# A change to a kernel

A Trainium2 kernel in raw Bass. Each change is traced through the code before it is run; then its result is given, and at the end why.

## The inputs

From the reference program:

~~~python
kernel_name = 'mk_dlrm_tower_d1_rec_r8_3bea3f'
~~~

The reference program's inputs, by name, type and shape:

~~~text
r_dense_features: float32 [2048, 128]
ids: int32 [2048, 26]
tbl_0: float32 [12500, 128]
tbl_1: float32 [125000, 128]
tbl_2: float32 [1250, 128]
tbl_3: float32 [12500, 128]
tbl_4: float32 [12500, 128]
tbl_5: float32 [12500, 128]
tbl_6: float32 [1250, 128]
tbl_7: float32 [12500, 128]
tbl_8: float32 [1250, 128]
tbl_9: float32 [12500, 128]
tbl_10: float32 [1000, 128]
tbl_11: float32 [1250, 128]
tbl_12: float32 [12500, 128]
tbl_13: float32 [1250, 128]
tbl_14: float32 [1000, 128]
tbl_15: float32 [1250, 128]
tbl_16: float32 [12500, 128]
tbl_17: float32 [1000, 128]
tbl_18: float32 [1000, 128]
tbl_19: float32 [1000, 128]
tbl_20: float32 [1000, 128]
tbl_21: float32 [1250, 128]
tbl_22: float32 [1250, 128]
tbl_23: float32 [1250, 128]
tbl_24: float32 [1000, 128]
tbl_25: float32 [1000, 128]
W_top1: float32 [607, 512]
b_top1: float32 [512]
W_top2: float32 [512, 256]
b_top2: float32 [256]
W_top3: float32 [256, 1]
~~~

## The kernel

This version passes the check below.

~~~python
import numpy as np
import concourse.bass as bass
import concourse.mybir as mybir
from contextlib import ExitStack
FP32 = mybir.dt.float32
FP32R = mybir.dt.float32r
INT32 = mybir.dt.int32
UINT32 = mybir.dt.uint32
ALU = mybir.AluOpType
ACT = mybir.ActivationFunctionType
BATCH, D = 2048, 128
TABLE_ROWS = [12500, 125000, 1250, 12500, 12500, 12500, 1250, 12500, 1250, 12500, 1000, 1250, 12500,
              1250, 1000, 1250, 12500, 1000, 1000, 1000, 1000, 1250, 1250, 1250, 1000, 1000]
N_TABLES = len(TABLE_ROWS)
HID1, HID2 = 512, 256
ONEHOT_ROWS = 1000
ONEHOT = [f for f in range(N_TABLES) if TABLE_ROWS[f] == ONEHOT_ROWS][:7]
GATHERED = [f for f in range(N_TABLES) if f not in ONEHOT]
NO, NG = len(ONEHOT), len(GATHERED)
F = 1 + N_TABLES
ORDER = [0] + [1 + f for f in GATHERED] + [1 + f for f in ONEHOT]
TILE = 128
TILES = BATCH // TILE
SC = 4
SUPERS = TILES // SC
SCB = SC * TILE
S4 = 4
GRP = TILE // S4
KROWS = 125
KT = ONEHOT_ROWS // KROWS
HALF = F // 2
JEXT = F + HALF
PI = 9
NP3 = F // PI
PAIRS = PI * HALF
TRF = 4
NTR = -(-NG // TRF)
GPB = 4
NGR = GRP // GPB
RING = 4
def dlrm_tower(nc, dense_t, idx_rows, ids_onehot, tables, w_dense, w_pairs, b1, w2, b2, w3, out):
    ctx = ExitStack()
    with ctx:
        def sb(name, shape, dt=FP32):
            return ctx.enter_context(nc.sbuf_tensor(name, shape, dt))
        def ps(name, shape):
            return ctx.enter_context(nc.psum_tensor(name, shape, FP32))
        def sem(name):
            return ctx.enter_context(nc.semaphore(name))
        rows = sb("rows", [128, SC, NG, D])
        idx_all = sb("idx_all", [128, TILES * NG], INT32)
        idx = sb("idx", [128, SC, NG], INT32)
        feat = sb("feat", [128, 2, GRP, S4, F])
        picked = sb("picked", [128, NO, SCB])
        tab_hi = sb("tab_hi", [KROWS, NO, KT, D], FP32R)
        tab_lo = sb("tab_lo", [KROWS, NO, KT, D], FP32R)
        ids_bc = sb("ids_bc", [KROWS, NO, SCB], INT32)
        onehot = sb("onehot", [KROWS, RING, SCB], FP32R)
        row_int = sb("row_int", [KROWS, KT], INT32)
        row_no = sb("row_no", [KROWS, KT])
        gram = sb("gram", [S4 * F, S4 * F, GRP])
        pairs = sb("pairs", [PAIRS, 2, NP3, TILE])
        dense = sb("dense", [128, BATCH])
        wd = feat[:, 1].rearrange("p g s f -> p (g s f)")[:, 0:2 * HID1].rearrange("p (h n) -> p h n", h=2)
        wds = sb("wds", [128, HID1])
        wp = sb("wp", [PAIRS, NP3, HID1])
        w2s = sb("w2s", [128, HID1 // 128, HID2])
        w3s = sb("w3s", [128, HID2 // 128])
        b1s = sb("b1s", [128, HID1 // 128])
        b2s = sb("b2s", [128, HID2 // 128])
        h1 = sb("h1", [128, HID1 // 128, TILE])
        h2 = sb("h2", [128, HID2 // 128, TILE])
        y = sb("y", [1, BATCH])
        ident = sb("ident", [128, 128])
        scratch = [nc.dram_tensor(f"gram_scratch{p}", [S4, (F + 1) * JEXT * GRP], FP32, kind="Internal").ap()
                   for p in range(2)]
        ps_tr = ps("ps_tr", [128, 2, 512])
        ps_gr = ps("ps_gr", [128, 2, 512])
        ps_oh = ps("ps_oh", [128, 2, 512])
        ps_l1 = ps("ps_l1", [128, 512])
        ps_l2 = ps("ps_l2", [128, 512])
        idx_in = sem("idx_in")
        tile_begun = sem("tile_begun")
        idx_set = sem("idx_set")
        rows_in = [sem(f"rows_in{t}") for t in range(SC)]
        tab_in = [sem(f"tab_in{n}") for n in range(4)]
        tab_h = sem("tab_h")
        tab_l = sem("tab_l")
        ids_in = sem("ids_in")
        w_in = sem("w_in")
        dense_in = sem("dense_in")
        rowno_i = sem("rowno_i")
        rowno_f = sem("rowno_f")
        ident0 = sem("ident0")
        ident1 = sem("ident1")
        wds_ok = sem("wds_ok")
        oh_set = sem("oh_set")
        oh_used = sem("oh_used")
        pick_sb = sem("pick_sb")
        tr_ps = sem("tr_ps")
        tr_sb = [sem("tr_sb_act"), sem("tr_sb_dve")]
        side = sem("side")
        gr_ps = sem("gr_ps")
        gr_sb = [sem("gr_sb_act"), sem("gr_sb_dve")]
        scr_in = sem("scr_in")
        pairs_in = [sem("pairs_in0"), sem("pairs_in1")]
        l1_ps = sem("l1_ps")
        l1_sb = sem("l1_sb")
        l2_ps = sem("l2_ps")
        l2_sb = sem("l2_sb")
        l3_ps = sem("l3_ps")
        y_sb = sem("y_sb")
        y_out = sem("y_out")
        W_IN = 16 * 6
        SCRW = 16 * 2 * S4
        PRW = 16 * NP3 * S4
        def fills(par, n):
            return (n + 1 - par) // 2
        def tr_copy(t, j):
            n = min(TRF, NG - TRF * j)
            f0 = 1 + TRF * j
            return (feat[:, t % 2, :, :, f0:f0 + n].rearrange("d g s f -> d f s g"),
                    ps_tr[:, (NTR * t + j) % 2, 0:n * TILE].rearrange("d (f s g) -> d f s g", f=n, s=S4))
        def gr_copy(q):
            return (gram[:, :, GPB * q:GPB * q + GPB],
                    ps_gr[0:S4 * F, q % 2, 0:GPB * S4 * F].rearrange("p (g c) -> p c g", g=GPB))
        block = ctx.enter_context(nc.Block())
        @block.sync
        def _(sp):
            def load_ids(k):
                sp.dma_start(ids_bc[:], ids_onehot[:, bass.ds(k * SCB, SCB)].unsqueeze(0)
                             .to_broadcast([KROWS, NO, SCB])).then_inc(ids_in, 16)
            sp.dma_start(idx_all[:], idx_rows).then_inc(idx_in, 16)
            load_ids(0)
            for n in range(NO):
                if n >= 4:
                    sp.wait_ge(tab_l, n - 3)
                sp.dma_start(rows[0:KROWS, 2 + n % 2, 8 * (n // 2 % 2):8 * (n // 2 % 2) + 8, :],
                             tables[ONEHOT[n]].rearrange("(p k) d -> p k d", k=KT)).then_inc(tab_in[n % 4], 16)
            sp.dma_start(dense[:], dense_t).then_inc(dense_in, 16)
            def superchunk(k, first, last):
                for t in range(SC):
                    tile = SC * k + t
                    n_gram = sp.compute_val(NGR // 2 * (tile + 1))
                    n_back = sp.compute_val(PRW * (2 * k + t // 2))
                    n_scratch = sp.compute_val(SCRW * (tile + 1))
                    n_layer1 = None if first and t < 2 else sp.compute_val(tile - 1)
                    if t == SC - 1 and not last:
                        sp.wait_ge(oh_set, NO * KT * (k + 1))
                        load_ids(k + 1)
                    sp.wait_ge(gr_sb[0], n_gram)
                    sp.wait_ge(gr_sb[1], n_gram)
                    if not (first and t < 2):
                        sp.wait_ge(l1_ps, n_layer1)
                        sp.wait_ge(pairs_in[t % 2], n_back)
                    for s in range(S4):
                        block_s = gram[F * s:F * s + F, F * s:F * s + F, :]
                        to = scratch[t % 2][s, 0:F * JEXT * GRP].rearrange("(i j g) -> i j g", i=F, j=JEXT)
                        sp.dma_start(to[:, 0:F, :], block_s).then_inc(scr_in, 16)
                        sp.dma_start(to[F - HALF:F, F:JEXT, :],
                                     gram[F * s + F - HALF:F * s + F, F * s:F * s + HALF, :]).then_inc(scr_in, 16)
                    sp.wait_ge(scr_in, n_scratch)
                    for a in range(NP3):
                        for s in range(S4):
                            at = (a * PI * (JEXT + 1) + 1) * GRP
                            skew = scratch[t % 2][s, at:at + PI * (JEXT + 1) * GRP].rearrange(
                                "(i k g) -> i k g", i=PI, k=JEXT + 1)[:, 0:HALF, :]
                            sp.dma_start(pairs[:, t % 2, a, GRP * s:GRP * s + GRP], skew).then_inc(pairs_in[t % 2], 16)
            superchunk(0, True, False)
            with sp.Fori(1, SUPERS - 1) as k:
                superchunk(k, False, False)
            superchunk(SUPERS - 1, False, True)
            sp.wait_ge(y_sb, TILES)
            sp.dma_start(out.rearrange("b o -> o b"), y[:]).then_inc(y_out, 16)
            sp.wait_ge(y_out, 16)
        @block.gpsimd
        def _(pool):
            def superchunk(k, first):
                for t in range(SC):
                    tile = SC * k + t
                    if not first:
                        pool.wait_ge(tr_ps, NTR * (tile - SC + 1))
                    nc.gpsimd.tensor_copy(idx[:, t, :], idx_all[:, bass.ds(tile * NG, NG)]).then_inc(idx_set, 1)
                    pool.wait_ge(idx_set, tile + 1)
                    pool.sem_inc(tile_begun, 1)
                    if first and t == 2:
                        pool.wait_ge(tab_l, NO)
                    for n, f in enumerate(GATHERED):
                        pool.indirect_dma_start(
                            out=rows[:, t, n, :], out_offset=None, in_=tables[f],
                            in_offset=bass.IndirectOffsetOnAxis(ap=idx[:, t, n:n + 1].bitcast(UINT32), axis=0),
                        ).then_inc(rows_in[t], 16)
            nc.gpsimd.iota(row_int[:], pattern=[[1, KT]], base=0, channel_multiplier=KT).then_inc(rowno_i, 1)
            nc.gpsimd.memset(ident[:], 0.0).then_inc(ident0, 1)
            pool.wait_ge(ident0, 1)
            nc.gpsimd.affine_select(out=ident[:], in_=ident[:], compare_op=ALU.not_equal, fill=1.0, base=0,
                                    pattern=[[-1, 128]], channel_multiplier=1).then_inc(ident1, 1)
            pool.wait_ge(idx_in, 16)
            superchunk(0, True)
            with pool.Fori(1, SUPERS) as k:
                superchunk(k, False)
        @block.scalar
        def _(act):
            act.dma_start(wd, w_dense.rearrange("(h p) n -> p h n", h=2)).then_inc(w_in, 16)
            act.dma_start(wp[:], w_pairs.rearrange("(a p) n -> p a n", a=NP3)).then_inc(w_in, 16)
            act.dma_start(w2s[:], w2.rearrange("(c p) n -> p c n", p=128)).then_inc(w_in, 16)
            with nc.allow_non_contiguous_dma(reason="a few columns"):
                act.dma_start(w3s[:], w3.rearrange("(c p) o -> p (c o)", p=128)).then_inc(w_in, 16)
                act.dma_start(b1s[:], b1.rearrange("(c p) -> p c", p=128)).then_inc(w_in, 16)
                act.dma_start(b2s[:], b2.rearrange("(c p) -> p c", p=128)).then_inc(w_in, 16)
            for n in range(NO):
                act.wait_ge(tab_in[n % 4], 16 * (n // 4 + 1))
                act.copy(tab_hi[:, n], rows[0:KROWS, 2 + n % 2, 8 * (n // 2 % 2):8 * (n // 2 % 2) + 8, :]).then_inc(tab_h, 1)
            act.wait_ge(w_in, W_IN)
            def pick_out(k, first):
                for n in range(NO):
                    act.wait_ge(oh_used, KT * (NO * k + n + 1))
                    if n == 0 and not first:
                        act.wait_ge(side, 2 * SC * k)
                    act.copy(picked[:, n, :], ps_oh[:, n % 2, :]).then_inc(pick_sb, 1)
            def relu1(tile):
                for c in range(HID1 // 128):
                    if c == 0:
                        act.wait_ge(l1_ps, tile + 1)
                    act.activation(h1[:, c, :], ps_l1[:, c * TILE:(c + 1) * TILE], ACT.Relu,
                                   bias=b1s[:, c:c + 1]).then_inc(l1_sb, 1)
            def superchunk(k, first):
                pick_out(k, first)
                for t in range(SC):
                    tile = SC * k + t
                    if first and t == 1:
                        act.wait_ge(wds_ok, 1)
                    for j in range(NTR):
                        if (NTR * t + j) % 2 == 0:
                            if j < 2 and not (first and t < 2):
                                act.wait_ge(gr_ps, NGR * (tile - 1))
                            act.wait_ge(tr_ps, NTR * tile + j + 1)
                            act.copy(*tr_copy(t, j)).then_inc(tr_sb[0], 1)
                    for q in range(0, NGR, 2):
                        if q == 0:
                            act.wait_ge(scr_in, SCRW * tile)
                        act.wait_ge(gr_ps, NGR * tile + q + 1)
                        act.copy(*gr_copy(q)).then_inc(gr_sb[0], 1)
                        if q == NGR - 4 and not (first and t < 2):
                            relu1(tile - 2)
            superchunk(0, True)
            with act.Fori(1, SUPERS) as k:
                superchunk(k, False)
            relu1(TILES - 2)
            relu1(TILES - 1)
        @block.vector
        def _(dve):
            dve.wait_ge(rowno_i, 1)
            nc.vector.tensor_copy(row_no[:], row_int[:]).then_inc(rowno_f, 1)
            dve.wait_ge(rowno_f, 1)
            for n in range(NO):
                dve.wait_ge(tab_h, n + 1)
                nc.vector.tensor_tensor(tab_lo[:, n], rows[0:KROWS, 2 + n % 2, 8 * (n // 2 % 2):8 * (n // 2 % 2) + 8, :],
                                        tab_hi[:, n].bitcast(FP32), ALU.subtract).then_inc(tab_l, 1)
            def make_onehots(k, first):
                dve.wait_ge(ids_in, 16 * (k + 1))
                for n in range(NO):
                    for kt in range(KT):
                        m = n * KT + kt
                        if not (first and m < RING):
                            dve.wait_ge(oh_used, NO * KT * k + m + 1 - RING)
                        nc.vector.tensor_scalar(onehot[:, m % RING, :], ids_bc[:, n, :], row_no[:, kt:kt + 1], None,
                                                ALU.is_equal).then_inc(oh_set, 1)
            def relu2(tile):
                for c in range(HID2 // 128):
                    if c == 0:
                        dve.wait_ge(l2_ps, tile + 1)
                    nc.vector.tensor_scalar(h2[:, c, :], ps_l2[:, c * TILE:(c + 1) * TILE], b2s[:, c:c + 1], 0.0,
                                            ALU.add, ALU.max).then_inc(l2_sb, 1)
            def take_y(tile):
                dve.wait_ge(l3_ps, tile + 1)
                nc.vector.tensor_copy(y[:, bass.ds(tile * TILE, TILE)],
                                      ps_l2[0:1, HID2:HID2 + TILE]).then_inc(y_sb, 1)
            def superchunk(k, first):
                make_onehots(k, first)
                if first:
                    dve.wait_ge(w_in, W_IN)
                    nc.vector.tensor_tensor(wds[:], wd[:, 0], wd[:, 1], ALU.add).then_inc(wds_ok, 1)
                    dve.wait_ge(dense_in, 16)
                for t in range(SC):
                    tile = SC * k + t
                    if not (first and t < 2):
                        dve.wait_ge(gr_ps, NGR * (tile - 1))
                    nc.vector.tensor_copy(feat[:, t % 2, :, :, 0].rearrange("d g s -> d s g"),
                                          dense[:, bass.ds(tile * TILE, TILE)].rearrange("d (s g) -> d s g", s=S4)
                                          ).then_inc(side, 1)
                    if t == 0:
                        dve.wait_ge(pick_sb, NO * (k + 1))
                    nc.vector.tensor_copy(feat[:, t % 2, :, :, 1 + NG:F].rearrange("d g s f -> d f s g"),
                                          picked[:, :, t * TILE:(t + 1) * TILE].rearrange("d f (s g) -> d f s g", s=S4)
                                          ).then_inc(side, 1)
                    for j in range(NTR):
                        if (NTR * t + j) % 2 == 1:
                            dve.wait_ge(tr_ps, NTR * tile + j + 1)
                            nc.vector.tensor_copy(*tr_copy(t, j)).then_inc(tr_sb[1], 1)
                    for q in range(1, NGR, 2):
                        if q == 1:
                            dve.wait_ge(scr_in, SCRW * tile)
                        if q == NGR - 1 and not (first and t < 2):
                            relu2(tile - 2)
                        dve.wait_ge(gr_ps, NGR * tile + q + 1)
                        nc.vector.tensor_copy(*gr_copy(q)).then_inc(gr_sb[1], 1)
                    if not (first and t < 2):
                        take_y(tile - 2)
            superchunk(0, True)
            with dve.Fori(1, SUPERS) as k:
                superchunk(k, False)
            for tile in range(TILES - 2, TILES):
                relu2(tile)
                take_y(tile)
        @block.tensor
        def _(pe):
            def pick(k, first):
                for n in range(NO):
                    if first and n < 2:
                        pass
                    elif n < 2:
                        pe.wait_ge(pick_sb, NO * k)
                    else:
                        pe.wait_ge(pick_sb, NO * k + n - 1)
                    if first:
                        pe.wait_ge(tab_l, n + 1)
                    for kt in range(KT):
                        m = n * KT + kt
                        pe.wait_ge(oh_set, NO * KT * k + m + 1)
                        pe.matmul(ps_oh[:, n % 2, :], tab_hi[:, n, kt, :], onehot[:, m % RING, :],
                                  start=(kt == 0), stop=False)
                        last = pe.matmul(ps_oh[:, n % 2, :], tab_lo[:, n, kt, :], onehot[:, m % RING, :],
                                         start=False, stop=(kt == KT - 1))
                        last.then_inc(oh_used, 1)
            def layer1(tile, par, n_par):
                pe.wait_ge(pairs_in[par], PRW * n_par)
                for c in range(HID1 // 128):
                    cols = slice(c * 128, (c + 1) * 128)
                    to = ps_l1[:, cols]
                    pe.matmul(to, wds[:, cols], dense[:, bass.ds(tile * TILE, TILE)], start=True, stop=False)
                    for a in range(NP3):
                        last = pe.matmul(to, wp[:, a, cols], pairs[:, par, a, :], start=False, stop=(a == NP3 - 1))
                last.then_inc(l1_ps, 1)
            def layer2(tile):
                pe.wait_ge(l1_sb, HID1 // 128 * (tile + 1))
                for m in range(HID2 // 128):
                    for c in range(HID1 // 128):
                        last = pe.matmul(ps_l2[:, m * TILE:(m + 1) * TILE], w2s[:, c, m * 128:(m + 1) * 128], h1[:, c, :],
                                         start=(c == 0), stop=(c == HID1 // 128 - 1))
                last.then_inc(l2_ps, 1)
            def layer3(tile):
                pe.wait_ge(l2_sb, HID2 // 128 * (tile + 1))
                for m in range(HID2 // 128):
                    last = pe.matmul(ps_l2[0:1, HID2:HID2 + TILE], w3s[:, m:m + 1], h2[:, m, :],
                                     start=(m == 0), stop=(m == HID2 // 128 - 1))
                last.then_inc(l3_ps, 1)
            def superchunk(k, first):
                pick(k, first)
                for t in range(SC):
                    tile = SC * k + t
                    mlp = not (first and t < 2)
                    pe.wait_ge(rows_in[t], 16 * NG * (k + 1))
                    for j in range(NTR):
                        n = NTR * t + j
                        if not (first and n < 2):
                            pe.wait_ge(tr_sb[n % 2], (NTR * SC // 2) * k + fills(n % 2, n))
                        for i in range(min(TRF, NG - TRF * j)):
                            last = pe.transpose(ps_tr[:, n % 2, i * TILE:(i + 1) * TILE],
                                                rows[:, t, TRF * j + i, :], ident[:])
                        last.then_inc(tr_ps, 1)
                    done = NTR * (t + 1)
                    pe.wait_ge(tr_sb[0], (NTR * SC // 2) * k + fills(0, done))
                    pe.wait_ge(tr_sb[1], (NTR * SC // 2) * k + fills(1, done))
                    pe.wait_ge(side, 2 * (tile + 1))
                    for q in range(NGR):
                        if not (first and t == 0 and q < 2):
                            pe.wait_ge(gr_sb[q % 2], NGR // 2 * tile + q // 2)
                        for i in range(GPB):
                            g = q * GPB + i
                            four = feat[:, t % 2, g].rearrange("d s f -> d (s f)")
                            last = pe.matmul(ps_gr[0:S4 * F, q % 2, i * S4 * F:(i + 1) * S4 * F], four, four,
                                             start=True, stop=True)
                        last.then_inc(gr_ps, 1)
                        if mlp and q == NGR - 3:
                            if first and t == 2:
                                pe.wait_ge(w_in, W_IN)
                                pe.wait_ge(wds_ok, 1)
                            else:
                                pe.wait_ge(l1_sb, HID1 // 128 * (tile - 2))
                            layer1(tile - 2, t % 2, 2 * k + t // 2)
                        if mlp and q == NGR - 2:
                            if not (first and t == 2):
                                pe.wait_ge(y_sb, tile - 2)
                            layer2(tile - 2)
                        if mlp and q == NGR - 1:
                            layer3(tile - 2)
            pe.wait_ge(ident1, 1)
            superchunk(0, True)
            with pe.Fori(1, SUPERS) as k:
                superchunk(k, False)
            for tile in range(TILES - 2, TILES):
                pe.wait_ge(l1_sb, HID1 // 128 * tile)
                layer1(tile, tile % 2, tile // 2 + 1)
                pe.wait_ge(y_sb, tile)
                layer2(tile)
                layer3(tile)
def kernel(**inputs):
    import concourse.bacc as bacc
    from concourse.bass_utils import run_bass_kernel_spmd
    a = {n: np.asarray(v) for n, v in inputs.items()}
    pair_row = np.zeros((F, F), np.int64)
    i0, i1 = np.triu_indices(F, k=1)
    pair_row[i0, i1] = D + np.arange(len(i0))
    order = []
    for i in range(F):
        for k in range(1, HALF + 1):
            i_ref, j_ref = ORDER[i], ORDER[(i + k) % F]
            order.append(pair_row[min(i_ref, j_ref), max(i_ref, j_ref)])
    w1 = a["W_top1"]
    n_pairs = len(order)
    arrays = {
        "dense_t": a["r_dense_features"].T,
        "idx_rows": a["ids"][:, GATHERED].reshape(TILES, TILE, NG).transpose(1, 0, 2).reshape(TILE, TILES * NG),
        "ids_onehot": a["ids"][:, ONEHOT].T,
        "w_dense": np.concatenate([w1[:D], w1[D + n_pairs:]]),
        "w_pairs": w1[np.array(order)],
        "b1": a["b_top1"], "w2": a["W_top2"], "b2": a["b_top2"], "w3": a["W_top3"],
    }
    arrays.update({f"tbl_{f}": a[f"tbl_{f}"] for f in range(N_TABLES)})
    arrays = {n: np.ascontiguousarray(v) for n, v in arrays.items()}
    nc = bacc.Bacc("TRN2", target_bir_lowering=False, num_devices=1)
    ap = {n: nc.dram_tensor(n, v.shape, mybir.dt.from_np(v.dtype), kind="ExternalInput").ap() for n, v in arrays.items()}
    out = nc.dram_tensor("y_out", (BATCH, 1), FP32, kind="ExternalOutput").ap()
    dlrm_tower(nc, ap["dense_t"], ap["idx_rows"], ap["ids_onehot"], [ap[f"tbl_{f}"] for f in range(N_TABLES)],
               ap["w_dense"], ap["w_pairs"], ap["b1"], ap["w2"], ap["b2"], ap["w3"], out)
    r = run_bass_kernel_spmd(nc, [arrays], core_ids=[0])
    return r.results[0]["y_out"]
~~~

## The check

Each version is built for the chip and then run in the instruction-level simulator with its race detector on. The run must end, and the outputs must be finite and agree with the reference within bounds. A version can fail by a data race, a semaphore race, a deadlock, NaN or inf, wrong values, a read of memory that it has not written, or a refusal by the build. The simulator fills memory that was never written with NaN and refuses most reads of bytes that still belong to an earlier tile.

## Change 1, to the kernel above

~~~diff
--- before.py
+++ after.py
@@ -35,9 +35,12 @@
 PAIRS = PI * HALF
 TRF = 4
 NTR = -(-NG // TRF)
+Q_L1, Q_L2, Q_L3 = 3, 5, 7
 GPB = 4
 NGR = GRP // GPB
 RING = 4
+BATCH_OH = RING // 2
+BATCHES = KT // BATCH_OH
 def dlrm_tower(nc, dense_t, idx_rows, ids_onehot, tables, w_dense, w_pairs, b1, w2, b2, w3, out):
     ctx = ExitStack()
     with ctx:
@@ -201,6 +204,9 @@
                 superchunk(k, False)
         @block.scalar
         def _(act):
+            for n in range(NO):
+                act.wait_ge(tab_in[n % 4], 16 * (n // 4 + 1))
+                act.copy(tab_hi[:, n], rows[0:KROWS, 2 + n % 2, 8 * (n // 2 % 2):8 * (n // 2 % 2) + 8, :]).then_inc(tab_h, 1)
             act.dma_start(wd, w_dense.rearrange("(h p) n -> p h n", h=2)).then_inc(w_in, 16)
             act.dma_start(wp[:], w_pairs.rearrange("(a p) n -> p a n", a=NP3)).then_inc(w_in, 16)
             act.dma_start(w2s[:], w2.rearrange("(c p) n -> p c n", p=128)).then_inc(w_in, 16)
@@ -208,16 +214,18 @@
                 act.dma_start(w3s[:], w3.rearrange("(c p) o -> p (c o)", p=128)).then_inc(w_in, 16)
                 act.dma_start(b1s[:], b1.rearrange("(c p) -> p c", p=128)).then_inc(w_in, 16)
                 act.dma_start(b2s[:], b2.rearrange("(c p) -> p c", p=128)).then_inc(w_in, 16)
-            for n in range(NO):
-                act.wait_ge(tab_in[n % 4], 16 * (n // 4 + 1))
-                act.copy(tab_hi[:, n], rows[0:KROWS, 2 + n % 2, 8 * (n // 2 % 2):8 * (n // 2 % 2) + 8, :]).then_inc(tab_h, 1)
             act.wait_ge(w_in, W_IN)
-            def pick_out(k, first):
-                for n in range(NO):
-                    act.wait_ge(oh_used, KT * (NO * k + n + 1))
-                    if n == 0 and not first:
-                        act.wait_ge(side, 2 * SC * k)
-                    act.copy(picked[:, n, :], ps_oh[:, n % 2, :]).then_inc(pick_sb, 1)
+            def pick_out(k, first, n):
+                act.wait_ge(oh_used, BATCHES * (NO * k + n + 1))
+                if n == 0 and not first:
+                    act.wait_ge(side, 2 * SC * k)
+                act.copy(picked[:, n, :], ps_oh[:, n % 2, :]).then_inc(pick_sb, 1)
+            def transposed(k, first, t, j):
+                if (NTR * t + j) % 2 == 0:
+                    if j < 2 and not (first and t < 2):
+                        act.wait_ge(gr_ps, NGR * (SC * k + t - 1))
+                    act.wait_ge(tr_ps, NTR * (SC * k + t) + j + 1)
+                    act.copy(*tr_copy(t, j)).then_inc(tr_sb[0], 1)
             def relu1(tile):
                 for c in range(HID1 // 128):
                     if c == 0:
@@ -225,23 +233,25 @@
                     act.activation(h1[:, c, :], ps_l1[:, c * TILE:(c + 1) * TILE], ACT.Relu,
                                    bias=b1s[:, c:c + 1]).then_inc(l1_sb, 1)
             def superchunk(k, first):
-                pick_out(k, first)
+                for n in range(NO):
+                    pick_out(k, first, n)
+                    if not first and n >= NO - NTR:
+                        transposed(k, first, 0, n - (NO - NTR))
+                if first:
+                    for j in range(NTR):
+                        transposed(k, first, 0, j)
+                    act.wait_ge(wds_ok, 1)
                 for t in range(SC):
                     tile = SC * k + t
-                    if first and t == 1:
-                        act.wait_ge(wds_ok, 1)
-                    for j in range(NTR):
-                        if (NTR * t + j) % 2 == 0:
-                            if j < 2 and not (first and t < 2):
-                                act.wait_ge(gr_ps, NGR * (tile - 1))
-                            act.wait_ge(tr_ps, NTR * tile + j + 1)
-                            act.copy(*tr_copy(t, j)).then_inc(tr_sb[0], 1)
-                    for q in range(0, NGR, 2):
-                        if q == 0:
-                            act.wait_ge(scr_in, SCRW * tile)
-                        act.wait_ge(gr_ps, NGR * tile + q + 1)
-                        act.copy(*gr_copy(q)).then_inc(gr_sb[0], 1)
-                        if q == NGR - 4 and not (first and t < 2):
+                    for q in range(NGR):
+                        if q % 2 == 0:
+                            if q == 0 and not (first and t == 0):
+                                act.wait_ge(scr_in, SCRW * tile)
+                            act.wait_ge(gr_ps, NGR * tile + q + 1)
+                            act.copy(*gr_copy(q)).then_inc(gr_sb[0], 1)
+                        if t < SC - 1 and q < NTR:
+                            transposed(k, first, t + 1, q)
+                        if q == Q_L1 and not (first and t < 2):
                             relu1(tile - 2)
             superchunk(0, True)
             with act.Fori(1, SUPERS) as k:
@@ -253,19 +263,20 @@
             dve.wait_ge(rowno_i, 1)
             nc.vector.tensor_copy(row_no[:], row_int[:]).then_inc(rowno_f, 1)
             dve.wait_ge(rowno_f, 1)
-            for n in range(NO):
+            def split_table(n):
                 dve.wait_ge(tab_h, n + 1)
                 nc.vector.tensor_tensor(tab_lo[:, n], rows[0:KROWS, 2 + n % 2, 8 * (n // 2 % 2):8 * (n // 2 % 2) + 8, :],
                                         tab_hi[:, n].bitcast(FP32), ALU.subtract).then_inc(tab_l, 1)
-            def make_onehots(k, first):
-                dve.wait_ge(ids_in, 16 * (k + 1))
-                for n in range(NO):
-                    for kt in range(KT):
-                        m = n * KT + kt
-                        if not (first and m < RING):
-                            dve.wait_ge(oh_used, NO * KT * k + m + 1 - RING)
-                        nc.vector.tensor_scalar(onehot[:, m % RING, :], ids_bc[:, n, :], row_no[:, kt:kt + 1], None,
-                                                ALU.is_equal).then_inc(oh_set, 1)
+            def make_onehots(k, first, n):
+                for h in range(BATCHES):
+                    m = n * BATCHES + h
+                    if not (first and m < 2):
+                        dve.wait_ge(oh_used, NO * BATCHES * k + m - 1)
+                    for i in range(BATCH_OH):
+                        kt = h * BATCH_OH + i
+                        last = nc.vector.tensor_scalar(onehot[:, kt % RING, :], ids_bc[:, n, :],
+                                                       row_no[:, kt:kt + 1], None, ALU.is_equal)
+                    last.then_inc(oh_set, 1)
             def relu2(tile):
                 for c in range(HID2 // 128):
                     if c == 0:
@@ -276,35 +287,52 @@
                 dve.wait_ge(l3_ps, tile + 1)
                 nc.vector.tensor_copy(y[:, bass.ds(tile * TILE, TILE)],
                                       ps_l2[0:1, HID2:HID2 + TILE]).then_inc(y_sb, 1)
+            def side_features(k, first, t):
+                if not (first and t < 2):
+                    dve.wait_ge(gr_ps, NGR * (SC * k + t - 1))
+                nc.vector.tensor_copy(feat[:, t % 2, :, :, 0].rearrange("d g s -> d s g"),
+                                      dense[:, bass.ds((SC * k + t) * TILE, TILE)].rearrange("d (s g) -> d s g", s=S4)
+                                      ).then_inc(side, 1)
+                if t == 0:
+                    dve.wait_ge(pick_sb, NO * (k + 1))
+                nc.vector.tensor_copy(feat[:, t % 2, :, :, 1 + NG:F].rearrange("d g s f -> d f s g"),
+                                      picked[:, :, t * TILE:(t + 1) * TILE].rearrange("d f (s g) -> d f s g", s=S4)
+                                      ).then_inc(side, 1)
+            def transposed(k, first, t, j):
+                if (NTR * t + j) % 2 == 1:
+                    if j < 2 and not (first and t < 2):
+                        dve.wait_ge(gr_ps, NGR * (SC * k + t - 1))
+                    dve.wait_ge(tr_ps, NTR * (SC * k + t) + j + 1)
+                    nc.vector.tensor_copy(*tr_copy(t, j)).then_inc(tr_sb[1], 1)
             def superchunk(k, first):
-                make_onehots(k, first)
+                dve.wait_ge(ids_in, 16 * (k + 1))
+                for n in range(NO):
+                    if first:
+                        split_table(n)
+                    make_onehots(k, first, n)
+                    if not first and n >= NO - NTR:
+                        transposed(k, first, 0, n - (NO - NTR))
                 if first:
                     dve.wait_ge(w_in, W_IN)
                     nc.vector.tensor_tensor(wds[:], wd[:, 0], wd[:, 1], ALU.add).then_inc(wds_ok, 1)
+                    for j in range(NTR):
+                        transposed(k, first, 0, j)
                     dve.wait_ge(dense_in, 16)
+                side_features(k, first, 0)
                 for t in range(SC):
                     tile = SC * k + t
-                    if not (first and t < 2):
-                        dve.wait_ge(gr_ps, NGR * (tile - 1))
-                    nc.vector.tensor_copy(feat[:, t % 2, :, :, 0].rearrange("d g s -> d s g"),
-                                          dense[:, bass.ds(tile * TILE, TILE)].rearrange("d (s g) -> d s g", s=S4)
-                                          ).then_inc(side, 1)
-                    if t == 0:
-                        dve.wait_ge(pick_sb, NO * (k + 1))
-                    nc.vector.tensor_copy(feat[:, t % 2, :, :, 1 + NG:F].rearrange("d g s f -> d f s g"),
-                                          picked[:, :, t * TILE:(t + 1) * TILE].rearrange("d f (s g) -> d f s g", s=S4)
-                                          ).then_inc(side, 1)
-                    for j in range(NTR):
-                        if (NTR * t + j) % 2 == 1:
-                            dve.wait_ge(tr_ps, NTR * tile + j + 1)
-                            nc.vector.tensor_copy(*tr_copy(t, j)).then_inc(tr_sb[1], 1)
-                    for q in range(1, NGR, 2):
-                        if q == 1:
-                            dve.wait_ge(scr_in, SCRW * tile)
-                        if q == NGR - 1 and not (first and t < 2):
+                    if t < SC - 1:
+                        side_features(k, first, t + 1)
+                    for q in range(NGR):
+                        if q % 2 == 1:
+                            if q == 1 and not (first and t == 0):
+                                dve.wait_ge(scr_in, SCRW * tile)
+                            dve.wait_ge(gr_ps, NGR * tile + q + 1)
+                            nc.vector.tensor_copy(*gr_copy(q)).then_inc(gr_sb[1], 1)
+                        if t < SC - 1 and q < NTR:
+                            transposed(k, first, t + 1, q)
+                        if q == Q_L2 and not (first and t < 2):
                             relu2(tile - 2)
-                        dve.wait_ge(gr_ps, NGR * tile + q + 1)
-                        nc.vector.tensor_copy(*gr_copy(q)).then_inc(gr_sb[1], 1)
                     if not (first and t < 2):
                         take_y(tile - 2)
             superchunk(0, True)
@@ -315,24 +343,45 @@
                 take_y(tile)
         @block.tensor
         def _(pe):
-            def pick(k, first):
-                for n in range(NO):
-                    if first and n < 2:
-                        pass
-                    elif n < 2:
-                        pe.wait_ge(pick_sb, NO * k)
-                    else:
-                        pe.wait_ge(pick_sb, NO * k + n - 1)
-                    if first:
-                        pe.wait_ge(tab_l, n + 1)
-                    for kt in range(KT):
-                        m = n * KT + kt
-                        pe.wait_ge(oh_set, NO * KT * k + m + 1)
-                        pe.matmul(ps_oh[:, n % 2, :], tab_hi[:, n, kt, :], onehot[:, m % RING, :],
+            def pick(k, first, n):
+                if n >= 2:
+                    pe.wait_ge(pick_sb, NO * k + n - 1)
+                elif not first:
+                    pe.wait_ge(pick_sb, NO * k)
+                if first:
+                    pe.wait_ge(tab_l, n + 1)
+                for h in range(BATCHES):
+                    pe.wait_ge(oh_set, BATCHES * (NO * k + n) + h + 1)
+                    for i in range(BATCH_OH):
+                        kt = h * BATCH_OH + i
+                        pe.matmul(ps_oh[:, n % 2, :], tab_hi[:, n, kt, :], onehot[:, kt % RING, :],
                                   start=(kt == 0), stop=False)
-                        last = pe.matmul(ps_oh[:, n % 2, :], tab_lo[:, n, kt, :], onehot[:, m % RING, :],
+                        last = pe.matmul(ps_oh[:, n % 2, :], tab_lo[:, n, kt, :], onehot[:, kt % RING, :],
                                          start=False, stop=(kt == KT - 1))
-                        last.then_inc(oh_used, 1)
+                    last.then_inc(oh_used, 1)
+            def transposes(k, first, t, j):
+                if j == 0:
+                    pe.wait_ge(rows_in[t], 16 * NG * (k + 1))
+                n = NTR * t + j
+                if not (first and n < 2):
+                    pe.wait_ge(tr_sb[n % 2], (NTR * SC // 2) * k + fills(n % 2, n))
+                for i in range(min(TRF, NG - TRF * j)):
+                    last = pe.transpose(ps_tr[:, n % 2, i * TILE:(i + 1) * TILE], rows[:, t, TRF * j + i, :], ident[:])
+                last.then_inc(tr_ps, 1)
+            def interactions(k, first, t, q):
+                tile = SC * k + t
+                if q == 0:
+                    done = NTR * (t + 1)
+                    pe.wait_ge(tr_sb[0], (NTR * SC // 2) * k + fills(0, done))
+                    pe.wait_ge(tr_sb[1], (NTR * SC // 2) * k + fills(1, done))
+                    pe.wait_ge(side, 2 * (tile + 1))
+                if not (first and t == 0 and q < 2):
+                    pe.wait_ge(gr_sb[q % 2], NGR // 2 * tile + q // 2)
+                for i in range(GPB):
+                    four = feat[:, t % 2, q * GPB + i].rearrange("d s f -> d (s f)")
+                    last = pe.matmul(ps_gr[0:S4 * F, q % 2, i * S4 * F:(i + 1) * S4 * F], four, four,
+                                     start=True, stop=True)
+                last.then_inc(gr_ps, 1)
             def layer1(tile, par, n_par):
                 pe.wait_ge(pairs_in[par], PRW * n_par)
                 for c in range(HID1 // 128):
@@ -356,44 +405,32 @@
                                      start=(m == 0), stop=(m == HID2 // 128 - 1))
                 last.then_inc(l3_ps, 1)
             def superchunk(k, first):
-                pick(k, first)
+                for n in range(NO):
+                    pick(k, first, n)
+                    if not first and n >= NO - NTR:
+                        transposes(k, first, 0, n - (NO - NTR))
+                if first:
+                    for j in range(NTR):
+                        transposes(k, first, 0, j)
                 for t in range(SC):
                     tile = SC * k + t
                     mlp = not (first and t < 2)
-                    pe.wait_ge(rows_in[t], 16 * NG * (k + 1))
-                    for j in range(NTR):
-                        n = NTR * t + j
-                        if not (first and n < 2):
-                            pe.wait_ge(tr_sb[n % 2], (NTR * SC // 2) * k + fills(n % 2, n))
-                        for i in range(min(TRF, NG - TRF * j)):
-                            last = pe.transpose(ps_tr[:, n % 2, i * TILE:(i + 1) * TILE],
-                                                rows[:, t, TRF * j + i, :], ident[:])
-                        last.then_inc(tr_ps, 1)
-                    done = NTR * (t + 1)
-                    pe.wait_ge(tr_sb[0], (NTR * SC // 2) * k + fills(0, done))
-                    pe.wait_ge(tr_sb[1], (NTR * SC // 2) * k + fills(1, done))
-                    pe.wait_ge(side, 2 * (tile + 1))
                     for q in range(NGR):
-                        if not (first and t == 0 and q < 2):
-                            pe.wait_ge(gr_sb[q % 2], NGR // 2 * tile + q // 2)
-                        for i in range(GPB):
-                            g = q * GPB + i
-                            four = feat[:, t % 2, g].rearrange("d s f -> d (s f)")
-                            last = pe.matmul(ps_gr[0:S4 * F, q % 2, i * S4 * F:(i + 1) * S4 * F], four, four,
-                                             start=True, stop=True)
-                        last.then_inc(gr_ps, 1)
-                        if mlp and q == NGR - 3:
+                        interactions(k, first, t, q)
+                        if t < SC - 1 and q < NTR:
+                            transposes(k, first, t + 1, q)
+                        if mlp and q == Q_L1:
                             if first and t == 2:
                                 pe.wait_ge(w_in, W_IN)
                                 pe.wait_ge(wds_ok, 1)
                             else:
                                 pe.wait_ge(l1_sb, HID1 // 128 * (tile - 2))
                             layer1(tile - 2, t % 2, 2 * k + t // 2)
-                        if mlp and q == NGR - 2:
+                        if mlp and q == Q_L2:
                             if not (first and t == 2):
                                 pe.wait_ge(y_sb, tile - 2)
                             layer2(tile - 2)
-                        if mlp and q == NGR - 1:
+                        if mlp and q == Q_L3:
                             layer3(tile - 2)
             pe.wait_ge(ident1, 1)
             superchunk(0, True)
~~~

### Trace

1. The diff in order, without judgement.
 - Constants: `Q_L1, Q_L2, Q_L3 = 3, 5, 7`, `BATCH_OH = RING // 2` = 2, `BATCHES = KT // BATCH_OH` = 4.
 - Scalar: the seven `tab_hi` copies move ahead of the weight DMAs. `pick_out` goes per table and waits `oh_used` in units of `BATCHES`. `transposed` is split out and issued a tile ahead; `relu1` goes at q = 3.
 - Vector: `split_table` is interleaved with `make_onehots`; one `oh_set` increment per two one-hots; ring slot is `kt % RING`. `side_features` and `transposed` run a tile ahead; `relu2` goes at q = 5.
 - Tensor: `pick` goes per table, one `oh_used` per batch. `transposes` and `interactions` are interleaved; MLP layers go at q = 3, 5, 7.
 - No hunk touches the sync block or the body of the gpsimd block.

2. Sizes. Eight tables have 1000 rows, the first seven are taken: NO = 7, NG = 19, NTR = 5, NGR = 8, KT = 8. There are 16 tiles, so SUPERS = 4.

3. Table staging. Sync issues load n = 4 after `tab_l >= 1`, n = 5 after 2, n = 6 after 3. Can the interleaved DVE reach `split_table(2)` before ACT finishes all seven copies? `make_onehots(0)` has m = 0..3; m = 3 waits `oh_used >= 2`, which PE gives with `tab_l >= 1`. `make_onehots(1)` ends at m = 7, waiting `oh_used >= 6`; PE pick of n = 1 needs `tab_l >= 2` and no `pick_sb`. So `split_table(2)` runs, `tab_l` = 3, and load 6 is released. For n = 2, PE waits `pick_sb >= 1`, given by ACT after its copies and `w_in`, none of which needs a later DVE step except the ones already reached. The start does not lock.

4. One-hot ring. Batch m writes slots 2h % 4 and the next one, and waits `oh_used >= 28k + m - 1`, meaning batch m-2 was consumed; batch m-2 held the same two slots since BATCHES is even. Only the second `tensor_scalar` of a pair increments `oh_set`. The Trainium skill's PSUM page describes the VectorE queue as strict FIFO, and its VectorE page has each unheld-for pipeline drained before the next op, so the first of the pair is finished when the second signals. On PE, matmuls complete in program order, so `last.then_inc(oh_used, 1)` covers all four reads. This ring is sound.

5. Users of the two changed units. `oh_used` is waited on by ACT (`BATCHES * (NO * k + n + 1)`), DVE (above), nowhere else: consistent. `oh_set` is waited on by PE, `BATCHES * (NO * k + n) + h + 1`: for k = 0 the last is 28, for k = 1 the first is 29: consistent with 28 increments per superchunk. The third place is sync: `if t == SC - 1 and not last: sp.wait_ge(oh_set, NO * KT * (k + 1))`. For k = 0 this is 7 * 8 * 1 = 56.

6. Can `oh_set` reach 56 while sync stands there? Superchunk 0 on DVE adds NO * BATCHES = 28. The next increments come in superchunk 1, whose first line is `dve.wait_ge(ids_in, 16 * (k + 1))`, that is 32. `ids_in` is raised only by `load_ids`; `load_ids(0)` gave 16, and `load_ids(1)` sits directly behind the wait for 56. Sync waits for DVE's 56, DVE waits for sync's 32. No other instruction increments either semaphore. The cycle is closed on every schedule.

7. Does the run get that far without an earlier fault? Weight staging: `wd` lies in `feat[:, 1]`. ACT writes only `feat[:, 0]` in `transposed(k, first, 0, j)` before `act.wait_ge(wds_ok, 1)`; DVE reads `wd` for `wds` before its own `side_features(…, 1)`, and its wait `tr_ps >= 4` in between, which PE meets only after waiting for DVE's n = 1 copy behind `wds`, orders the two. No overlap with live data.

8. Transposes, first superchunk. n = 0..4 for tile 0: PE at n = 2 waits `tr_sb[0] >= 1`, at n = 3 `tr_sb[1] >= 1`; ACT drains n = 0, 2, 4 and DVE 1, 3. At n = 5 PE waits `fills(1, 5)` = 2, met by 1 and 3. For tile 2, ACT n = 10 and DVE n = 11 wait `gr_ps >= 8`, so `feat[:, 0]` is rewritten only after tile 0's grams; `side_features(…, 2)` waits the same 8. For tile 3 the waits are 16. Each bank of `ps_tr` has a single reader engine and PE refills it only after that copy.

9. Gram copies. Tile 1 on ACT waits `scr_in >= 128` at q = 0 and DVE at q = 1, each after the four blocks' eight DMAs of tile 0. Tile 0 skips the wait, whose value would be 0. Safe.

10. MLP positions. t = 2: PE runs `layer1(0)` after q = 3 with `pairs_in[0] >= PRW`; ACT's `relu1` follows its own q = 3 slot. `layer2` at q = 5 needs `l1_sb >= 4`, and DVE's `relu2` comes after its q = 5 copy, which only needs the q = 5 gram already issued. `layer3` at q = 7 needs `l2_sb >= 2`, then `take_y`. At t = 3 `scr_in >= 384` is fulfilled by tiles 0 to 2, before sync blocks. Tile 3's grams and copies therefore finish.

11. State at the stop. Sync is at `oh_set >= 56` with value 28; DVE at `ids_in >= 32` with value 16; PE in `pick(1, …, 0)` at `oh_set >= 29`; ACT at `oh_used >= 32` with value 28. Gpsimd can progress only as far as `tr_ps` allows. Tile 3's scratch DMAs are never issued.

12. Weighing. No new operand form, shape or buffer appears that would make the build refuse. The pair-wise increment on DVE is the riskiest possible earlier race, and queue order closes it. The unchanged sync wait in units of KT against a semaphore now counted in units of BATCHES is certain on every schedule. The forecast is a deadlock at the end of the first superchunk.

Verdict before the run: it deadlocks (chance of passing: 2 in 100).

### Result

The version deadlocked.

~~~text
DeadlockException: Deadlock detected!
simulate(): machine quiescent with 13 timeline(s) still parked — deadlock:
  Core 0: SP waits for DVE, DVE waits for SP.
  The program has branches, so an instruction said to be still to come may never run.
  Core 0: SP is stuck at I-137 (DMACopy, kernel.py:134): oh_set (Sem121) is 28 and must be >= 56. DVE I-1504 (TensorScalarPtr, kernel.py:277) would add 1, but comes 2 instructions after I-3214, where DVE is stuck; 27 more instructions would add to it.
  Core 0: DVE is stuck at I-3214 (FusedRegOps, just before kernel.py:277): ids_in (Sem113) is 16 and must be >= 32. SP I-137 (DMACopy, kernel.py:134) would add 16, but SP is stuck at it; 1 more instruction would add to it.
  Core 0: PL is stuck at I-3191 (FusedRegOps, just before kernel.py:186): tr_ps (Sem124) is 20 and must be >= 25. PE I-2467 (Matmult, kernel.py:369) would add 1, but comes 64 instructions after I-2365, where PE is stuck; 19 more instructions would add to it.
  Core 0: PE is stuck at I-2365 (Matmult, kernel.py:357): oh_set (Sem121) is 28 and must be >= 29. DVE I-1504 (TensorScalarPtr, kernel.py:277) would add 1, but comes 2 instructions after I-32
~~~

## Trying a fix

Steps 5 and 6 found this. SP is stuck with `oh_set` at 28 against 56, and DVE with `ids_in` at 16 against 32. The remaining wait must count in `BATCHES`, like PE's; every other printed use of `oh_set` and `oh_used` already does.

~~~diff
--- before.py
+++ after.py
@@ -150,5 +150,5 @@
                     n_layer1 = None if first and t < 2 else sp.compute_val(tile - 1)
                     if t == SC - 1 and not last:
-                        sp.wait_ge(oh_set, NO * KT * (k + 1))
+                        sp.wait_ge(oh_set, NO * BATCHES * (k + 1))
                         load_ids(k + 1)
                     sp.wait_ge(gr_sb[0], n_gram)
~~~

The threshold becomes 28 per superchunk, reached exactly when the last one-hot has read `ids_bc`, so the reload is both released and safe. The loop bodies now run for the first time: ring parity, 10 transposes per bank and superchunk, `picked` behind `side`, and the boundary waits on `gr_ps` all recount correctly. The remaining risk is a race in those bodies, above all around the one-hot that signals nothing, though superchunk 0 already used that pattern. Chance of passing: 91 in 100.

The patched version passed the check.

The pass confirms the diagnosis and, for the first time, the loop bodies of sync, scalar, vector and tensor with their superchunk boundaries; the patched version was not run on a chip. Gpsimd had already run its loop body once before the lock: `tr_ps >= 25` is its wait for tile 8. The ten per bank and superchunk counted above are calls of `transposes`, each of up to four transposes. The patch cures the fault: it rescales one threshold, so `load_ids(k + 1)` is still held until the superchunk's one-hots have signalled. It adds no order and gives up no part of the change. No other printed wait on `oh_set` or `oh_used` keeps the old unit.

## Why change 1 failed

The rule comes from the code: a wait must count in the unit in which its producers increment. Before the change every one-hot raised `oh_set`, so a superchunk supplied exactly `NO * KT`, and the wait guarded `ids_bc` with a threshold that was reached. A chip would hang too, since by the printed code no schedule supplies the missing increments.

The trace in hindsight. The forecast was right. Step 5 found the stale unit and step 6 closed the cycle; steps 8 and 11 agree with the printed values.

Step 4 is false where it says the VectorE page "has each unheld-for pipeline drained before the next op". The Trainium skill's VectorE page says that a next op that is not held starts earlier, and that the DRAIN is no data-visibility fence. The step's closing of the one increment per pair rests on this, and step 12 leans on it again ("queue order closes it"). The patched version keeps the pair-wise increment, so the check accepts it; what a chip does there was not run.

To carry over. When a change makes a semaphore count batches instead of single instructions, list every wait on that semaphore in every engine's block, including blocks the diff leaves alone, and compare each threshold with the count its producers have reached once the guarded work is done. A threshold above that count can lock, even if a later loop pass would reach it, and one below it can let the wait pass too early.
